# A change to a kernel

A Trainium2 kernel in raw Bass. Each change is traced through the code before it is run; then its result is given, and at the end why.

## The inputs

The reference program's inputs, by name, type and shape:

~~~text
L0_attn_x: float32 [4, 1024, 128]
L0_attn_ln1_w: float32 [128]
L0_attn_ln1_b: float32 [128]
L0_attn_ln2_w: float32 [128]
L0_attn_ln2_b: float32 [128]
L0_attn_time_decay: float32 [128]
L0_attn_time_first: float32 [128]
L0_attn_tmk: float32 [128]
L0_attn_tmv: float32 [128]
L0_attn_tmr: float32 [128]
L0_attn_att_kw: float32 [128, 128]
L0_attn_att_vw: float32 [128, 128]
L0_attn_att_rw: float32 [128, 128]
L0_attn_att_ow: float32 [128, 128]
L0_attn_f_tmk: float32 [128]
L0_attn_f_tmr: float32 [128]
L0_attn_f_kw: float32 [512, 128]
L0_attn_f_rw: float32 [128, 128]
L0_attn_f_vw: float32 [128, 512]
L0_ffn_Wr: float32 [8, 128]
L0_ffn_W1: float32 [8, 512, 128]
L0_ffn_b1: float32 [8, 512]
L0_ffn_W2: float32 [8, 128, 512]
L0_ffn_b2: float32 [8, 128]
~~~

## The kernel

This version passes the check below. Parts that the changes do not touch are left out, as marked.

~~~python
import numpy as np
import concourse.bass as bass
from concourse import mybir
from contextlib import ExitStack
P = 128
BATCH, TIME, CH = 4, 1024, 128
TOK = 512
NT = TOK // P
CHUNKS = BATCH * TIME // TOK
PAIR = TIME // TOK
EXP = 8
HID = 512
HC = HID // P
EPS = 1e-5
NEG_BIG = -1e38
MASKED = -3e38
# ... lines 17 to 31 stand in the diff
    gpsimd=("moe_added",), sync=("out_stored",),
)
def build(nc, x, vec, projs, fk, fv, wr, w1, b1, w2, b2, out):
# ... lines 35 to 37 left out
    with ctx:
        def sb(name, shape, dt=f32):
            return ctx.enter_context(nc.sbuf_tensor(name, shape, dt))
        def sem(name):
            return ctx.enter_context(nc.semaphore(name))
        vec_sb = sb("vec_sb", [P, VECTORS])
        negw = sb("negw", [P, 1])
        proj_sb = sb("proj_sb", [P, len(PROJ), P])
        fk_sb = sb("fk_sb", [P, HID])
        fv_sb = sb("fv_sb", [P, HC, P])
# ... lines 48 to 54 stand in the diff
        rank = sb("rank", [P, EXP])
        neg_half = sb("neg_half", [P, NT])
        x_tok = [sb(f"x_tok{i}", [P, NT, CH]) for i in range(2)]
        xn_tok = [sb(f"xn_tok{i}", [P, NT, CH]) for i in range(2)]
        z_tok = sb("z_tok", [P, NT, CH])
# ... lines 60 to 66 stand in the diff
        ra, rb, rz = sb("ra", [P, NT]), sb("rb", [P, NT]), sb("rz", [P, NT])
        r2 = sb("r2", [P, NT])
        lg = sb("lg", [P, NT, EXP])
# ... lines 70 to 74 left out
        f1, f2 = sb("f1", [P, NT]), sb("f2", [P, NT])
        gap, ed = sb("gap", [P, NT]), sb("ed", [P, NT])
        dn, g1, g2 = sb("dn", [P, NT]), sb("g1", [P, NT]), sb("g2", [P, NT])
# ... lines 78 to 107 stand in the diff
        Y = bank("ps_y")
        A = [bank(f"ps_a{i}") for i in range(4)]
        w_dram = nc.dram_tensor("w_scratch", [CHUNKS, EXP, TOK], f32, kind="Internal").ap()
# ... lines 111 to 119 stand in the diff
            least = n * off + k
            ahead = n if any(name in names for names in AHEAD.values()) else 0
            if isinstance(b, int):
                if PAIR * n * b + least > 0:
                    eng.wait_ge(S[name], PAIR * n * b + least + ahead)
            else:
                assert least + ahead > 0, (name, off, k)
                eng.wait_ge(S[name], b * (PAIR * n) + (least + ahead))
        def signal_ahead(eng, which):
            for name in AHEAD[which]:
                eng.sem_inc(S[name], EVENTS[name])
        def steps(eng, own):
            count = [0]
            def step(ins):
                count[0] += 1
                ins.then_inc(own, 1)
                return count[0]
            def after(n):
                eng.wait_ge(own, n)
# ... lines 139 to 144 left out
        def schedule(eng, slot, restart=None):
# ... lines 146 to 155 left out
            last = CHUNKS // PAIR - 1
# ... lines 157 to 159 left out
        def has(b, off):
            return not isinstance(b, int) or 0 <= PAIR * b + off < CHUNKS
        def bcast(t):
            return t[:].rearrange("p (n o) -> p n o", o=1).to_broadcast([P, NT, EXP])
        block = ctx.enter_context(nc.Block())
        @block.sync
        def _(sp):
# ... lines 167 to 202 stand in the diff
        def _(pe):
            def split_mm(dst, w_h, w_l, a_h, a_l):
                nc.tensor.matmul(dst, w_h, a_h, start=True, stop=False)
                nc.tensor.matmul(dst, w_h, a_l, start=False, stop=False)
                return nc.tensor.matmul(dst, w_l, a_h, start=False, stop=True)
            def up(b, off, e):
# ... lines 209 to 215 stand in the diff
                        until(pe, "gelu_done", b, off - 1, (31, 32, 30)[i])
                    cols = slice(m * P, (m + 1) * P)
                    split_mm(H[i % 3][:], w1_hi[:, e, cols], w1_lo[:, e, cols], x_hi[off % 2][:],
                             x_lo[off % 2][:]).then_inc(S["up_done"], 1)
# ... lines 220 to 228 stand in the diff
                    last = nc.tensor.transpose(dst[:, n * P:(n + 1) * P], src(n), ident[:])
                last.then_inc(S[name], 1)
            def front(b, off):
                until(pe, "norm1", b, off, 1)
                until(pe, "fin_ready", b, off - 2, 1)
# ... lines 234 to 240 stand in the diff
                                    wr_hi[:], wr_lo[:])
                last.then_inc(S["logit_ps"], 1)
            def turn_w(b, off):
                until(pe, "w_ready", b, off, 1)
                for n in range(NT):
# ... lines 246 to 256 stand in the diff
                    nc.tensor.matmul(A[0][:], proj_sb[:, 0, :], xk[:], start=True, stop=True).then_inc(S["k_ps"], 1)
                    until(pe, "relu_done", b, off - 1, HC)
                    nc.tensor.matmul(A[1][:], proj_sb[:, 1, :], xv[:], start=True, stop=True).then_inc(S["v_ps"], 1)
                    if has(b, off + 1):
                        front(b, off + 1)
                if e == 1:
                    until(pe, "k_sb", b, off, 1)
                    nc.tensor.matmul(A[0][:], proj_sb[:, 2, :], xr[:], start=True, stop=True).then_inc(S["r_ps"], 1)
# ... lines 265 to 280 stand in the diff
                    last.then_inc(S["o_ps"], 1)
                if e == 5:
                    until(pe, "norm2", b, off, 1)
                    until(pe, "out_ready", b, off - 1, 1)
                    turn(A[3], lambda n: z2_tok[:, n, :], "h2T_ps")
                if e == 6:
                    until(pe, "mix2", b, off, 1)
                    until(pe, "rt_ready", b, off, 1)
                    nc.tensor.matmul(A[0][:], proj_sb[:, 4, :], xr2[:], start=True, stop=True).then_inc(S["fr_ps"], 1)
                    for j in range(HC):
# ... lines 291 to 300 left out
                        nc.tensor.matmul(A[(1, 2, 3, 1)[j]][:], fk_sb[:, j * P:(j + 1) * P], xk2[:],
                                         start=True, stop=True).then_inc(S["fk_ps"], 1)
                if e == 7:
                    until(pe, "relu_done", b, off, 2)
                    for j in range(HC):
                        until(pe, "kk_ready", b, off, j + 1)
# ... lines 307 to 320 stand in the diff
            turn(A[3], lambda n: fin[:, n * P:(n + 1) * P], "fin_ps")
        @block.scalar
        def _(act):
# ... lines 324 to 338 stand in the diff
                    until(act, name, b, off - 1, 1)
                    nc.scalar.activation(h[1][:, 0:1], h[0][:, TOK:TOK + 1], ACT.Copy)
# ... lines 341 to 346 stand in the diff
                until(act, "ed_arg", b, off, 1)
                nc.scalar.activation(ed[:], gap[:], ACT.Exp).then_inc(S["ed_ready"], 1)
            def take_w(b, off):
                until(act, "wT_ps", b, off, 1)
                until(act, "w_stored", b, off - 1, 16)
                nc.scalar.activation(wT[:], A[1][0:EXP, :], ACT.Copy).then_inc(S["wT_sb"], 1)
            def slot(b, off, e):
# ... lines 354 to 357 left out
                if e == 0:
                    until(act, "k_ps", b, off, 1)
                    until(act, "rw_ready", b, off - 1, 1)
                    nc.scalar.activation(kT[:], A[0][:], ACT.Copy).then_inc(S["k_sb"], 1)
                    until(act, "v_ps", b, off, 1)
                    nc.scalar.activation(vT[:], A[1][:], ACT.Copy).then_inc(S["v_sb"], 1)
                    if has(b, off + 1):
                        front(b, off + 1)
                if e == 2:
                    until(act, "args_ready", b, off, 1)
                    until(act, "r_ps", b, off, 1)
                    nc.scalar.activation(rt[:], A[0][:], ACT.Tanh, scale=0.5).then_inc(S["rt_ready"], 1)
                    nc.scalar.activation(ex[:], ex[:], ACT.Exp).then_inc(S["exp_done"], 1)
# ... lines 371 to 377 left out
                if e == 6:
                    until(act, "fr_ps", b, off, 1)
                    nc.scalar.activation(th[:], A[0][:], ACT.Tanh, scale=0.5).then_inc(S["th_ready"], 1)
                    until(act, "fv_ps", b, off - 1, 1)
                    for j in range(HC + 1):
                        if j < HC:
                            until(act, "fk_ps", b, off, j + 1)
                            nc.scalar.activation(kk[:, j, :], A[(1, 2, 3, 1)[j]][:], ACT.Relu)\
                              .then_inc(S["relu_done"], 1)
                        if j > 0:
# ... lines 388 to 402 stand in the diff
            V = nc.vector
            step, after, restart = steps(dve, dve_step)
            def stats(src, bn, mv, ve, name):
# ... lines 406 to 413 left out
            def normalize(dst, src, mv, r):
                for n in range(NT):
                    last = V.tensor_scalar(dst[:, n, :], src[:, n, :], mv[:, n, 0:1], r[:, n:n + 1],
                                           ALU.subtract, ALU.mult)
                return last
            def front_stats(b, off):
                until(dve, "x_loaded", b, off, 16)
                stats(x_tok[off % 2], bn1, mv1, ve1, "stat1")
            def front_norm(b, off):
                until(dve, "rstd1", b, off, 1)
                until(dve, "h2T_ps", b, off - 2, 1)
                until(dve, "zT_ps", b, off - 1, 1)
# ... lines 426 to 437 stand in the diff
                for dst, mu in outs:
                    last = V.scalar_tensor_tensor(out=dst[:], in0=diff[:], scalar=vec_sb[:, mu:mu + 1], in1=before,
                                                  op0=ALU.mult, op1=ALU.add)
                last.then_inc(S[name], 1)
            def mix1(b, off):
# ... lines 443 to 448 stand in the diff
                after(step(V.tensor_tensor(same[:], src[:], bcast(peak), ALU.is_equal)))
                after(step(V.tensor_tensor(tie_[:], same[:], rank[:].rearrange("p (o e) -> p o e", o=1)
                                           .to_broadcast([P, NT, EXP]), ALU.mult)))
                after(step(V.tensor_reduce(out=f[:], in_=tie_[:], op=ALU.max, axis=AX.X)))
                after(step(V.tensor_tensor(pick[:], tie_[:], bcast(f), ALU.is_equal)))
            def choose(b, off):
                until(dve, "logit_ps", b, off, 1)
                V.tensor_copy(lg[:].rearrange("p n e -> p (n e)"), A[1][:, 0:NT * EXP]).then_inc(S["logit_sb"], 1)
                until(dve, "logit_sb", b, off, 1)
# ... lines 458 to 463 stand in the diff
                until(dve, "ed_ready", b, off, 1)
                after(step(V.tensor_scalar(dn[:], ed[:], 1.0, None, ALU.add)))
                after(step(V.reciprocal(g1[:], dn[:])))
                t = step(V.tensor_tensor(g2[:], ed[:], g1[:], ALU.mult))
                u = step(V.tensor_tensor(wa[:], pick1[:], bcast(g1), ALU.mult))
                after(t)
                v = step(V.tensor_tensor(wb[:], pick2[:], bcast(g2), ALU.mult))
# ... lines 471 to 488 stand in the diff
                V.tensor_tensor(ex[:, E2B, :], kT[:], now, ALU.subtract)
                after(m)
# ... lines 491 to 533 stand in the diff
                until(dve, "th_ready", b, off, 1)
                until(dve, *(("mix1", b, off + 1, 1) if has(b, off + 1) else ("mix2", b, off, 1)))
                after(step(V.scalar_tensor_tensor(out=gated[:], in0=th[:], scalar=1.0, in1=A[2][:],
# ... lines 537 to 565 stand in the diff
                    until(dve, "o_ps", b, off, 1)
                    V.tensor_tensor(x1_tok[:].rearrange("p n c -> p (n c)"), A[2][:],
# ... lines 568 to 609 stand in the diff
            finish_gate(last, 1)
            finish_out(last, 1)
        @block.gpsimd
        def _(pool):
            G = nc.gpsimd
            step, after, restart = steps(pool, pool_step)
            def add_y(b, off, e):
# ... lines 617 to 623 stand in the diff
                until(pool, "norm1", b, off - 1, 1)
                var = mv1[:, :, 1:2].rearrange("p n o -> p (n o)")
                after(step(G.tensor_tensor(ra[:], ve1[:], neg_half[:], ALU.pow)))
                after(step(G.tensor_tensor(rb[:], ra[:], ra[:], ALU.mult)))
                after(step(G.tensor_tensor(rb[:], rb[:], var, ALU.mult)))
# ... lines 629 to 635 stand in the diff
                    add_y(b, off - 1, EXP - 1)
                if e == 3:
# ... lines 638 to 649 stand in the diff
            step(G.memset(ident[:], 0.0))
            after(step(G.memset(rank[:], 0.0)))
            G.affine_select(out=ident[:], in_=ident[:], compare_op=ALU.not_equal, fill=1.0, base=0,
                            pattern=[[-1, P]], channel_multiplier=1).then_inc(const_ready, 1)
# ... lines 654 to 668 stand in the diff
           L0_attn_time_first, L0_attn_tmk, L0_attn_tmv, L0_attn_tmr, L0_attn_att_kw, L0_attn_att_vw,
           L0_attn_att_rw, L0_attn_att_ow, L0_attn_f_tmk, L0_attn_f_tmr, L0_attn_f_kw, L0_attn_f_rw,
# ... lines 671 to 673 left out
    def lay(a):
        return np.ascontiguousarray(a)
    a = np.asarray
    arrays = dict(
# ... lines 678 to 683 left out
        fk=lay(a(L0_attn_f_kw).T),
        fv=lay(a(L0_attn_f_vw).T.reshape(HC, P, CH).transpose(1, 0, 2)),
# ... lines 686 to 692 stand in the diff
    args = [nc.dram_tensor(n, v.shape, mybir.dt.from_np(v.dtype), kind="ExternalInput").ap() for n, v in arrays.items()]
    out = nc.dram_tensor("out", (BATCH * TIME, CH), mybir.dt.float32, kind="ExternalOutput").ap()
# ... lines 695 to 697 left out
~~~

## The check

Each version is built for the chip and then run in the instruction-level simulator with its race detector on. The run must end, and the outputs must be finite and agree with the reference within bounds. A version can fail by a data race, a semaphore race, a deadlock, NaN or inf, wrong values, a read of memory that it has not written, or a refusal by the build. The simulator fills memory that was never written with NaN and refuses most reads of bytes that still belong to an earlier tile.

## Change 1, to the kernel above

~~~diff
--- before.py
+++ after.py
@@ -17,15 +17,24 @@
 (LN1_W, LN1_B, LN2_W, LN2_B, DECAY, FIRST, TMK, TMV, TMR, F_TMK, F_TMR) = range(11)
 VECTORS = 11
 PROJ = ("k", "v", "r", "o", "fr")
+PAIRS = HC // 2
+BY_VECTOR = [[True, True], [True, True], [True, False], [True, False], [True, False], [True, False],
+             [True, True], [True, True]]
+VECTOR_PAIRS = sum(map(sum, BY_VECTOR))
+def pair_count(e, j):
+    flat = [v for row in BY_VECTOR for v in row]
+    n = e * PAIRS + j
+    return sum(v == flat[n] for v in flat[:n + 1])
 EVENTS = dict(
     up_done=EXP * HC, y_done=EXP, k_ps=1, v_ps=1, r_ps=1, xnT_ps=1, zT_ps=1, logit_ps=1, wT_ps=1,
     o_ps=1, h2T_ps=1, fr_ps=1, fk_ps=HC, fv_ps=1, fin_ps=1,
     gelu_done=EXP * HC, k_sb=1, v_sb=1, h1_ready=1, exp_done=1, rt_ready=1, ed_ready=1, wT_sb=1,
-    h2_ready=1, th_ready=1, relu_done=HC, kk_ready=HC,
-    y_taken=EXP, xsplit=2, stat1=1, norm1=1, mix1=1, args_ready=1, logit_sb=1, ed_arg=1, w_ready=1,
-    rw_ready=1, x1_ready=1, stat2=1, norm2=1, mix2=1, fin_ready=1, out_ready=1,
-    moe_added=EXP - 1, rstd1=1, rstd2=1, n2_ready=1, xs_ready=1,
-    x_loaded=16, w_stored=16, w_spread=16, out_stored=16,
+    h2_ready=1, th_ready=1, x_hi_ready=1, act_hi=EXP * PAIRS - VECTOR_PAIRS, relu_done=HC, kk_ready=HC,
+    y_taken=EXP, xsplit=1, dve_lo=VECTOR_PAIRS, stat1=1, norm1=1, mix1=1, args_ready=1, logit_sb=1, ed_arg=1, w_ready=1,
+    rw_ready=1, bb_ready=1, x1_ready=1, stat2=1, norm2=1, mix2=1, fin_ready=1, out_ready=1,
+    moe_added=EXP - 1, rstd1=1, rstd2=1, n2_ready=1, den_ready=1, xs_ready=1,
+    pool_hi=VECTOR_PAIRS, pool_lo=EXP * PAIRS - VECTOR_PAIRS,
+    x_loaded=16, w_stored=16, w_spread_a=16, w_spread_b=16, out_stored=16,
 )
 AHEAD = dict(
     tensor=("fin_ps", "fk_ps", "fv_ps", "o_ps"), vector=("fin_ready", "mix2", "out_ready"),
@@ -48,7 +57,7 @@
         wr_sb = sb("wr_sb", [P, EXP])
         wr_hi, wr_lo = sb("wr_hi", [P, EXP], f32r), sb("wr_lo", [P, EXP], f32r)
         w1_hi, w1_lo = sb("w1_hi", [P, EXP, HID], f32r), sb("w1_lo", [P, EXP, HID], f32r)
-        w2_sb = sb("w2_sb", [P, EXP, HC, P])
+        w2_hi, w2_lo = sb("w2_hi", [P, EXP, HID], f32r), sb("w2_lo", [P, EXP, HID], f32r)
         b1_sb = sb("b1_sb", [P, EXP, HC])
         b2_sb = sb("b2_sb", [P, EXP])
         ident = sb("ident", [P, P])
@@ -60,7 +69,6 @@
         x1_tok = sb("x1_tok", [P, NT, CH])
         z2_tok = z_tok
         xs_tok = sb("xs_tok", [P, NT, CH])
-        out_sb = sb("out_sb", [P, NT, CH])
         bn1, bn2 = sb("bn1", [P, NT, 6]), sb("bn2", [P, NT, 6])
         mv1, mv2 = sb("mv1", [P, NT, 2]), sb("mv2", [P, NT, 2])
         ve1, ve2 = sb("ve1", [P, NT]), sb("ve2", [P, NT])
@@ -78,30 +86,27 @@
         wa, wb = sb("wa", [P, NT, EXP]), sb("wb", [P, NT, EXP])
         w_tok = sb("w_tok", [P, NT, EXP])
         wT = sb("wT", [EXP, TOK])
-        w_bc = [sb(f"w_bc{i}", [P, EXP, TOK]) for i in range(2)]
-        w1_raw = w_bc[1]
+        w_bc = sb("w_bc", [P, EXP, TOK])
         x_hi = [sb(f"x_hi{i}", [P, TOK], f32r) for i in range(2)]
         x_lo = [sb(f"x_lo{i}", [P, TOK], f32r) for i in range(2)]
         h1 = [sb(f"h1_{i}", [P, 1 + TOK]) for i in range(2)]
         h2 = [sb(f"h2_{i}", [P, 1 + TOK]) for i in range(2)]
         dif = sb("dif", [P, TOK])
         xk, xv, xr = (sb(n, [P, TOK]) for n in ("xk", "xv", "xr"))
-        xk2, xr2 = sb("xk2", [P, TOK]), sb("xr2", [P, TOK])
+        xk2, xr2 = xk, xr
         kT, vT = sb("kT", [P, TOK]), sb("vT", [P, TOK])
         rt = kT
-        pp = [sb(f"pp{i}", [P, 1 + TOK]) for i in range(2)]
-        aa = [sb(f"aa{i}", [P, 1 + TOK]) for i in range(2)]
-        bb = [sb(f"bb{i}", [P, 1 + TOK]) for i in range(2)]
+        pp, aa, bb = (sb(n, [P, 1 + TOK]) for n in ("pp", "aa", "bb"))
         ex = sb("ex", [P, 4, TOK])
         E1B, E2B, E1, E2 = range(4)
         n2, num, den, rw = (sb(n, [P, TOK]) for n in ("n2", "num", "den", "rw"))
-        e2v, pm = rw, num
-        th = sb("th", [P, TOK])
-        kk = sb("kk", [P, HC, TOK])
-        g = sb("g", [P, 2, HC, TOK])
+        e2v, th, pm, fin = rw, n2, n2, num
+        kk = ex
+        g_raw = sb("g_raw", [P, HC, TOK])
+        g_hi, g_lo = sb("g_hi", [P, 2, HC, TOK], f32r), sb("g_lo", [P, 2, HC, TOK], f32r)
         y_w = sb("y_w", [P, 2, TOK])
-        moe = sb("moe", [P, 2, TOK])
-        gated, fin = dif, sb("fin", [P, TOK])
+        moe = sb("moe", [P, TOK])
+        gated = dif
         def bank(name):
             return ctx.enter_context(nc.psum_tensor(name, [P, TOK], f32))
         H = [bank(f"ps_h{i}") for i in range(3)]
@@ -111,9 +116,17 @@
         x_t = x.rearrange("(q n p) c -> q p n c", n=NT, p=P)
         out_t = out.rearrange("(q n p) c -> q p n c", n=NT, p=P)
         S = {name: sem(name) for name in EVENTS}
-        x_in, vec_in, w1_in, late_in = sem("x_in"), sem("vec_in"), [sem(f"w1_in{e}") for e in range(EXP)], sem("late_in")
-        const_ready, w1_split, dve_const, negw_ready = sem("const_ready"), sem("w1_split"), sem("dve_const"), sem("negw_ready")
-        w1_hi_ready = sem("w1_hi_ready")
+        vec_in, wr_in, late_in = sem("vec_in"), sem("wr_in"), sem("late_in")
+        const_ready, dve_const, negw_ready = sem("const_ready"), sem("dve_const"), sem("negw_ready")
+        wr_rounded, wr_split = sem("wr_rounded"), sem("wr_split")
+        UNITS = 2 * EXP
+        unit_in = [sem(f"unit_in{u}") for u in range(UNITS)]
+        roundings = sem("roundings")
+        unit_rounded, unit_split = sem("unit_rounded"), sem("unit_split")
+        def unit_raw(u):
+            return ex[:, u % 12, :] if u % 12 < 4 else w_bc[:, u - 4, :]
+        def unit_part(u, w1_part, w2_part):
+            return (w2_part if u % 2 else w1_part)[:, u // 2, :]
         dve_step, pool_step, act_step = sem("dve_step"), sem("pool_step"), sem("act_step")
         def until(eng, name, b, off, k):
             n = EVENTS[name]
@@ -167,36 +180,51 @@
             signal_ahead(sp, "sync")
             sp.dma_start(x_tok[0][:], x_t[0]).then_inc(S["x_loaded"], 16)
             sp.dma_start(vec_sb[:], vec).then_inc(vec_in, 16)
-            sp.dma_start(wr_sb[:], wr).then_inc(vec_in, 16)
-            sp.dma_start(b1_sb[:], b1).then_inc(vec_in, 16)
-            sp.dma_start(b2_sb[:], b2).then_inc(vec_in, 16)
-            for e in range(EXP):
-                sp.dma_start(w1_raw[:, e, :], w1[:, e, :]).then_inc(w1_in[e], 16)
-            def spread(q):
+            sp.dma_start(wr_sb[:], wr).then_inc(wr_in, 16)
+            def load_unit(u):
+                sp.dma_start(unit_raw(u), unit_part(u, w1, w2)).then_inc(unit_in[u], 16)
+            def spread(q, half):
+                name = ("w_spread_a", "w_spread_b")[half]
+                until(sp, "y_taken", 0, q - 1, EXP // 2 * (half + 1))
+                es = slice(half * EXP // 2, (half + 1) * EXP // 2)
+                sp.dma_start(w_bc[:, es, :], w_dram[q:q + 1, es, :].to_broadcast([P, EXP // 2, TOK]))\
+                  .then_inc(S[name], 16)
+            def keep_w(q):
                 until(sp, "wT_sb", 0, q, 1)
                 sp.dma_start(w_dram[q], wT[:]).then_inc(S["w_stored"], 16)
                 until(sp, "w_stored", 0, q, 16)
-                until(sp, "y_taken", 0, q - 2, EXP)
-                if q == 1:
-                    sp.wait_ge(w1_split, EXP + 1)
-                sp.dma_start(w_bc[q % 2][:], w_dram[q:q + 1].to_broadcast([P, EXP, TOK]))\
-                  .then_inc(S["w_spread"], 16)
             def load(q):
                 until(sp, "xs_ready", 0, q - 2, 1)
                 until(sp, "x_loaded", 0, q - 1, 16)
                 sp.dma_start(x_tok[q % 2][:], x_t[q]).then_inc(S["x_loaded"], 16)
             def store(q):
                 until(sp, "out_ready", 0, q, 1)
-                sp.dma_start(out_t[q], out_sb[:]).then_inc(S["out_stored"], 16)
+                sp.dma_start(out_t[q], xs_tok[:]).then_inc(S["out_stored"], 16)
+            for u in range(2):
+                load_unit(u)
+            sp.dma_start(b1_sb[:], b1).then_inc(vec_in, 16)
+            sp.dma_start(b2_sb[:], b2).then_inc(vec_in, 16)
+            for u in range(2, 12):
+                load_unit(u)
             load(1)
-            spread(0)
+            for u in range(12, UNITS):
+                sp.wait_ge(unit_split, u - 12 + 1)
+                load_unit(u)
+            keep_w(0)
+            sp.wait_ge(unit_split, 8)
+            spread(0, 0)
+            sp.wait_ge(unit_split, 12)
+            spread(0, 1)
             for q in range(CHUNKS):
                 if q > 0:
                     store(q - 1)
                 if q + 1 < CHUNKS:
-                    spread(q + 1)
+                    keep_w(q + 1)
+                    spread(q + 1, 0)
                 if q + 2 < CHUNKS:
                     load(q + 2)
+                if q + 1 < CHUNKS:
+                    spread(q + 1, 1)
             store(CHUNKS - 1)
             until(sp, "out_stored", 0, CHUNKS - 1, 16)
         @block.tensor
@@ -209,7 +237,7 @@
                 for m in range(HC):
                     i = HC * e + m
                     if i == 0:
-                        until(pe, "xsplit", b, off, 2)
+                        until(pe, "xsplit", b, off, 1)
                     if i >= 3:
                         until(pe, "gelu_done", b, off, i - 2)
                     else:
@@ -220,9 +248,13 @@
             def down(b, off, e):
                 until(pe, "y_taken", b, off, e)
                 for m in range(HC):
-                    until(pe, "gelu_done", b, off, HC * e + m + 1)
-                    last = nc.tensor.matmul(Y[:], w2_sb[:, e, m, :], g[:, e % 2, m, :],
-                                            start=(m == 0), stop=(m == HC - 1))
+                    if m % 2 == 0:
+                        j = m // 2
+                        until(pe, "dve_lo" if BY_VECTOR[e][j] else "pool_lo", b, off, pair_count(e, j))
+                    w_h, w_l = (t[:, e, m * P:(m + 1) * P] for t in (w2_hi, w2_lo))
+                    nc.tensor.matmul(Y[:], w_h, g_hi[:, e % 2, m, :], start=(m == 0), stop=False)
+                    nc.tensor.matmul(Y[:], w_h, g_lo[:, e % 2, m, :], start=False, stop=False)
+                    last = nc.tensor.matmul(Y[:], w_l, g_hi[:, e % 2, m, :], start=False, stop=(m == HC - 1))
                 last.then_inc(S["y_done"], 1)
             def turn(dst, src, name):
                 for n in range(NT):
@@ -234,7 +266,7 @@
                 turn(A[2], lambda n: xn_tok[off % 2][:, n, :], "xnT_ps")
                 turn(A[3], lambda n: z_tok[:, n, :], "zT_ps")
             def router(b, off):
-                until(pe, "xsplit", b, off, 2)
+                until(pe, "xsplit", b, off, 1)
                 for n in range(NT):
                     cols = slice(n * P, (n + 1) * P)
                     last = split_mm(A[1][:, n * EXP:(n + 1) * EXP], x_hi[off % 2][:, cols], x_lo[off % 2][:, cols],
@@ -246,11 +278,25 @@
                     last = nc.tensor.transpose(A[1][0:EXP, n * P:(n + 1) * P], w_tok[:, n, :], ident[:])
                 last.then_inc(S["wT_ps"], 1)
             def slot(b, off, e):
+                first = isinstance(b, int) and PAIR * b + off == 0 and e < 2
+                if first:
+                    pe.wait_ge(unit_split, 2 * (e + 1) + 1)
                 if e + 1 < EXP:
                     up(b, off, e + 1)
                 elif has(b, off + 1):
                     up(b, off + 1, 0)
+                if e == 1 and not (isinstance(b, int) and PAIR * b + off == 0):
+                    if has(b, off + 1):
+                        until(pe, "h1_ready", b, off + 1, 1)
+                    until(pe, "fin_ready", b, off - 1, 1)
+                    turn(A[3], lambda n: fin[:, n * P:(n + 1) * P], "fin_ps")
+                if first:
+                    pe.wait_ge(unit_split, 2 * e + 2)
                 down(b, off, e)
+                if first and e == 0:
+                    pe.wait_ge(late_in, 16 * 3)
+                if first and e == 1:
+                    pe.wait_ge(unit_split, UNITS)
                 if e == 0:
                     until(pe, "mix1", b, off, 1)
                     until(pe, "th_ready", b, off - 1, 1)
@@ -265,16 +311,12 @@
                     if has(b, off + 1):
                         until(pe, "v_sb", b, off, 1)
                         router(b, off + 1)
-                        until(pe, "h1_ready", b, off + 1, 1)
-                    if not (isinstance(b, int) and PAIR * b + off == 0):
-                        until(pe, "fin_ready", b, off - 1, 1)
-                        turn(A[3], lambda n: fin[:, n * P:(n + 1) * P], "fin_ps")
                 if e == 3 and has(b, off + 1):
                     turn_w(b, off + 1)
                 if e == 4:
                     until(pe, "rw_ready", b, off, 1)
                     if has(b, off + 1):
-                        until(pe, "xsplit", b, off + 1, 2)
+                        until(pe, "xsplit", b, off + 1, 1)
                     for n in range(NT):
                         last = nc.tensor.matmul(A[2][:, n * P:(n + 1) * P], rw[:, n * P:(n + 1) * P], proj_sb[:, 3, :],
                                                 start=True, stop=True)
@@ -307,14 +349,13 @@
                         last = nc.tensor.matmul(A[2][:], fv_sb[:, j, :], kk[:, j, :], start=(j == 0), stop=(j == HC - 1))
                     last.then_inc(S["fv_ps"], 1)
             signal_ahead(pe, "tensor")
-            pe.wait_ge(const_ready, 4)
+            pe.wait_ge(const_ready, 2)
             front(0, 0)
-            pe.wait_ge(w1_split, 1)
+            pe.wait_ge(unit_split, 1)
+            up(0, 0, 0)
+            pe.wait_ge(wr_split, 1)
             router(0, 0)
             turn_w(0, 0)
-            pe.wait_ge(w1_split, EXP + 1)
-            up(0, 0, 0)
-            pe.wait_ge(late_in, 16 * 4)
             schedule(pe, slot)
             last = CHUNKS // PAIR - 1
             until(pe, "fin_ready", last, 1, 1)
@@ -324,15 +365,25 @@
             act.dma_start(proj_sb[:], projs).then_inc(late_in, 16)
             act.dma_start(fk_sb[:], fk).then_inc(late_in, 16)
             act.dma_start(fv_sb[:], fv).then_inc(late_in, 16)
-            act.dma_start(w2_sb[:], w2).then_inc(late_in, 16)
             def gelu(b, off, e):
+                def round_pair(j):
+                    until(act, "gelu_done", b, off, HC * e + 2 * j + 2)
+                    until(act, "y_done", b, off, e - 1)
+                    nc.scalar.activation(g_hi[:, e % 2, 2 * j:2 * j + 2, :], g_raw[:, 2 * j:2 * j + 2, :], ACT.Copy)\
+                      .then_inc(S["act_hi"], 1)
                 for m in range(HC):
                     i = HC * e + m
+                    if m % 2 == 0:
+                        before, j = (e - 1) % EXP, m // 2
+                        until(act, "dve_lo" if BY_VECTOR[before][j] else "pool_lo", b, off if e else off - 1,
+                              pair_count(before, j))
                     until(act, "up_done", b, off, i + 1)
-                    if m == 0:
-                        until(act, "y_done", b, off, e - 1)
-                    nc.scalar.activation(g[:, e % 2, m, :], H[i % 3][:], ACT.Gelu,
+                    nc.scalar.activation(g_raw[:, m, :], H[i % 3][:], ACT.Gelu,
                                          bias=b1_sb[:, e, m:m + 1]).then_inc(S["gelu_done"], 1)
+                    if m == 2 and not BY_VECTOR[e][0]:
+                        round_pair(0)
+                if not BY_VECTOR[e][1]:
+                    round_pair(1)
             def scaled(b, off, h, src, w_col, b_col, name, freed):
                 until(act, freed, b, off - 1, 1)
                 if off % 2 == 1:
@@ -341,6 +392,9 @@
                 nc.scalar.activation(h[off % 2][:, 1:1 + TOK], src, ACT.Identity, bias=vec_sb[:, b_col:b_col + 1],
                                      scale=vec_sb[:, w_col:w_col + 1]).then_inc(S[name], 1)
             def front(b, off):
+                until(act, "xnT_ps", b, off, 1)
+                until(act, "up_done", b, off - 2, EXP * HC)
+                nc.scalar.activation(x_hi[off % 2][:], A[2][:], ACT.Copy).then_inc(S["x_hi_ready"], 1)
                 until(act, "zT_ps", b, off, 1)
                 scaled(b, off, h1, A[3][:], LN1_W, LN1_B, "h1_ready", "mix1")
             def exp_gap(b, off):
@@ -388,15 +442,15 @@
                             until(act, "relu_done", b, off, j)
                             nc.scalar.activation(kk[:, j - 1, :], kk[:, j - 1, :], ACT.Square)\
                               .then_inc(S["kk_ready"], 1)
-            act.wait_ge(vec_in, 16 * 4)
+            act.wait_ge(vec_in, 16 * 3)
             nc.scalar.activation(negw[:], vec_sb[:, DECAY:DECAY + 1], ACT.Exp).then_inc(act_step, 1)
             act.wait_ge(act_step, 1)
             nc.scalar.activation(negw[:], negw[:], ACT.Copy, scale=-1.0).then_inc(negw_ready, 1)
-            act.wait_ge(dve_const, 5)
+            act.wait_ge(dve_const, 2)
             front(0, 0)
+            gelu(0, 0, 0)
             exp_gap(0, 0)
             take_w(0, 0)
-            gelu(0, 0, 0)
             schedule(act, slot)
         @block.vector
         def _(dve):
@@ -426,12 +480,16 @@
                 normalize(xn_tok[off % 2], x_tok[off % 2], mv1, ra)
                 normalize(z_tok, x_tok[off % 2], mv1, rz).then_inc(S["norm1"], 1)
             def split_x(b, off):
-                until(dve, "xnT_ps", b, off, 1)
-                until(dve, "up_done", b, off - 2, EXP * HC)
-                V.tensor_copy(x_hi[off % 2][:], A[2][:]).then_inc(S["xsplit"], 1)
-                until(dve, "xsplit", b, off, 1)
+                until(dve, "x_hi_ready", b, off, 1)
                 V.tensor_tensor(x_lo[off % 2][:], A[2][:], x_hi[off % 2][:].bitcast(f32), ALU.subtract)\
                  .then_inc(S["xsplit"], 1)
+            def split_g(b, off, e, j):
+                if not BY_VECTOR[e][j]:
+                    return
+                until(dve, "pool_hi", b, off, pair_count(e, j))
+                part = slice(2 * j, 2 * j + 2)
+                V.tensor_tensor(g_lo[:, e % 2, part, :], g_raw[:, part, :], g_hi[:, e % 2, part, :].bitcast(f32),
+                                ALU.subtract).then_inc(S["dve_lo"], 1)
             def mixes(h, diff, outs, name):
                 now, before = h[:, 1:1 + TOK], h[:, 0:TOK]
                 after(step(V.tensor_tensor(diff[:], now, before, ALU.subtract)))
@@ -443,6 +501,7 @@
                 until(dve, "h1_ready", b, off, 1)
                 until(dve, "r_ps", b, off - 1, 1)
                 until(dve, "mix2", b, off - 1, 1)
+                until(dve, "fk_ps", b, off - 1, HC)
                 mixes(h1[off % 2], dif, ((xk, TMK), (xv, TMV), (xr, TMR)), "mix1")
             def first_best(src, peak, same, tie_, f, pick):
                 after(step(V.tensor_reduce(out=peak[:], in_=src[:], op=ALU.max, axis=AX.X)))
@@ -458,6 +517,7 @@
                 first_best(lg, m1, eq, tie, f1, pick1)
                 after(step(V.scalar_tensor_tensor(out=lg2[:], in0=pick1[:], scalar=MASKED, in1=lg[:],
                                                   op0=ALU.mult, op1=ALU.add)))
+            def choose_second(b, off):
                 first_best(lg2, m2, eq2, tie2, f2, pick2)
                 V.tensor_tensor(gap[:], m2[:], m1[:], ALU.subtract).then_inc(S["ed_arg"], 1)
             def weigh(b, off):
@@ -471,18 +531,19 @@
                 after(v)
                 until(dve, "wT_ps", b, off - 1, 1)
                 V.tensor_tensor(w_tok[:], wa[:], wb[:], ALU.add).then_inc(S["w_ready"], 1)
+            half_step = [0]
+            def state_max(b, off):
+                until(dve, "k_sb", b, off, 1)
+                until(dve, "rw_ready", b, off - 1, 1)
+                for t, start in ((pp, NEG_BIG), (aa, 0.0), (bb, 0.0)):
+                    s = step(V.tensor_copy(t[:, 0:1], t[:, TOK:TOK + 1]) if off % 2 else V.memset(t[:, 0:1], start))
+                after(s)
+                half_step[0] = step(V.tensor_tensor_scan(
+                    pp[:, 1:1 + TOK], negw[:, 0:1].to_broadcast([P, TOK]), kT[:], pp[:, 0:1], ALU.add, ALU.max))
             def state_args(b, off):
-                i = off % 2
-                before, now = pp[i][:, 0:TOK], pp[i][:, 1:1 + TOK]
+                before, now = pp[:, 0:TOK], pp[:, 1:1 + TOK]
                 u = vec_sb[:, FIRST:FIRST + 1]
-                until(dve, "k_sb", b, off, 1)
-                if i:
-                    step(V.tensor_copy(pp[1][:, 0:1], pp[0][:, TOK:TOK + 1]))
-                    step(V.tensor_copy(aa[1][:, 0:1], aa[0][:, TOK:TOK + 1]))
-                    after(step(V.tensor_copy(bb[1][:, 0:1], bb[0][:, TOK:TOK + 1])))
-                s = step(V.tensor_tensor_scan(now, negw[:, 0:1].to_broadcast([P, TOK]), kT[:], pp[i][:, 0:1],
-                                              ALU.add, ALU.max))
-                after(s)
+                after(half_step[0])
                 m = step(V.scalar_tensor_tensor(out=pm[:], in0=kT[:], scalar=u, in1=before, op0=ALU.add, op1=ALU.max))
                 V.scalar_tensor_tensor(out=ex[:, E1B, :], in0=before, scalar=negw[:, 0:1], in1=now,
                                        op0=ALU.add, op1=ALU.subtract)
@@ -491,43 +552,44 @@
                 V.tensor_tensor(ex[:, E1, :], before, pm[:], ALU.subtract)
                 V.scalar_tensor_tensor(out=ex[:, E2, :], in0=kT[:], scalar=u, in1=pm[:],
                                        op0=ALU.add, op1=ALU.subtract).then_inc(S["args_ready"], 1)
-            sums_step = [0]
-            def scan_sums(b, off):
-                i = off % 2
+            def scan_weights(b, off):
                 until(dve, "exp_done", b, off, 1)
                 until(dve, "v_sb", b, off, 1)
                 until(dve, "o_ps", b, off - 1, 1)
-                t = step(V.tensor_tensor(e2v[:], ex[:, E2B, :], vT[:], ALU.mult))
-                u = step(V.tensor_tensor_scan(bb[i][:, 1:1 + TOK], ex[:, E1B, :], ex[:, E2B, :], bb[i][:, 0:1],
-                                              ALU.mult, ALU.add))
-                after(t)
-                v = step(V.tensor_tensor_scan(aa[i][:, 1:1 + TOK], ex[:, E1B, :], e2v[:], aa[i][:, 0:1],
-                                              ALU.mult, ALU.add))
-                after(u)
-                w = step(V.tensor_tensor(den[:], ex[:, E1, :], bb[i][:, 0:TOK], ALU.mult))
-                after(v)
-                step(V.tensor_tensor(num[:], ex[:, E1, :], aa[i][:, 0:TOK], ALU.mult))
-                after(w)
-                sums_step[0] = step(V.tensor_tensor(den[:], den[:], ex[:, E2, :], ALU.add))
+                V.tensor_tensor_scan(bb[:, 1:1 + TOK], ex[:, E1B, :], ex[:, E2B, :], bb[:, 0:1],
+                                     ALU.mult, ALU.add).then_inc(S["bb_ready"], 1)
+                half_step[0] = step(V.tensor_tensor(e2v[:], ex[:, E2B, :], vT[:], ALU.mult))
+            def scan_values(b, off):
+                after(half_step[0])
+                after(step(V.tensor_tensor_scan(aa[:, 1:1 + TOK], ex[:, E1B, :], e2v[:], aa[:, 0:1],
+                                                ALU.mult, ALU.add)))
+                half_step[0] = step(V.tensor_tensor(num[:], ex[:, E1, :], aa[:, 0:TOK], ALU.mult))
+            HALVES = (slice(0, TOK // 2), slice(TOK // 2, TOK))
             def receptance(b, off):
                 until(dve, "rt_ready", b, off, 1)
                 until(dve, "n2_ready", b, off, 1)
-                after(sums_step[0])
-                after(step(V.tensor_tensor(num[:], num[:], n2[:], ALU.add)))
-                t = step(V.scalar_tensor_tensor(out=num[:], in0=rt[:], scalar=1.0, in1=num[:],
-                                                op0=ALU.add, op1=ALU.mult))
-                after(step(V.reciprocal(den[:], den[:])))
-                V.scalar_tensor_tensor(out=rw[:], in0=num[:], scalar=0.5, in1=den[:], op0=ALU.mult, op1=ALU.mult).then_inc(S["rw_ready"], 1)
+                after(half_step[0])
+                t = step(V.tensor_tensor(num[:], num[:], n2[:], ALU.add))
+                until(dve, "den_ready", b, off, 1)
+                step(V.reciprocal(den[:, HALVES[0]], den[:, HALVES[0]]))
+                after(t)
+                half_step[0] = step(V.scalar_tensor_tensor(out=num[:], in0=rt[:], scalar=1.0, in1=num[:],
+                                                           op0=ALU.add, op1=ALU.mult))
+            def receptance_rest(b, off):
+                t = step(V.reciprocal(den[:, HALVES[1]], den[:, HALVES[1]]))
+                after(t)
+                V.scalar_tensor_tensor(out=rw[:], in0=num[:], scalar=0.5, in1=den[:], op0=ALU.mult, op1=ALU.mult)\
+                 .then_inc(S["rw_ready"], 1)
             def take_y(b, off, e):
-                if e == 0:
-                    until(dve, "w_spread", b, off, 16)
+                if e % (EXP // 2) == 0:
+                    until(dve, ("w_spread_a", "w_spread_b")[e // (EXP // 2)], b, off, 16)
                 until(dve, "y_done", b, off, e + 1)
                 if e == 2:
                     until(dve, "moe_added", b, off - 1, EXP - 1)
                 if e >= 3:
                     until(dve, "moe_added", b, off, e - 2)
-                dst = moe[:, off % 2, :] if e == 0 else y_w[:, e % 2, :]
-                V.scalar_tensor_tensor(out=dst, in0=Y[:], scalar=b2_sb[:, e:e + 1], in1=w_bc[off % 2][:, e, :],
+                dst = moe[:] if e == 0 else y_w[:, e % 2, :]
+                V.scalar_tensor_tensor(out=dst, in0=Y[:], scalar=b2_sb[:, e:e + 1], in1=w_bc[:, e, :],
                                        op0=ALU.add, op1=ALU.mult).then_inc(S["y_taken"], 1)
             def finish_gate(b, off):
                 until(dve, "fv_ps", b, off, 1)
@@ -537,29 +599,29 @@
                                                   op0=ALU.add, op1=ALU.mult)))
                 until(dve, "moe_added", b, off, EXP - 1)
                 until(dve, "fin_ps", b, off - 1, 1)
-                V.scalar_tensor_tensor(out=fin[:], in0=gated[:], scalar=0.5, in1=moe[:, off % 2, :],
+                V.scalar_tensor_tensor(out=fin[:], in0=gated[:], scalar=0.5, in1=moe[:],
                                        op0=ALU.mult, op1=ALU.add).then_inc(S["fin_ready"], 1)
             def finish_out(b, off):
                 until(dve, "fin_ps", b, off, 1)
                 until(dve, "xs_ready", b, off, 1)
-                until(dve, "out_stored", b, off - 1, 16)
-                V.tensor_tensor(out_sb[:].rearrange("p n c -> p (n c)"), A[3][:],
+                V.tensor_tensor(xs_tok[:].rearrange("p n c -> p (n c)"), A[3][:],
                                 xs_tok[:].rearrange("p n c -> p (n c)"), ALU.add).then_inc(S["out_ready"], 1)
             def slot(b, off, e):
                 first = isinstance(b, int) and PAIR * b + off == 0
+                ahead = has(b, off + 1)
+                nxt = (b, off, e + 1) if e + 1 < EXP else (b, off + 1, 0) if ahead else None
                 if e == 0 and not first:
                     finish_gate(b, off - 1)
                 if e == 1:
-                    if has(b, off + 1):
+                    if ahead:
                         split_x(b, off + 1)
-                    state_args(b, off)
-                if e == 2:
-                    if has(b, off + 1):
-                        choose(b, off + 1)
+                    state_max(b, off)
+                if e == 2 and ahead:
+                    choose(b, off + 1)
                 if e == 3:
-                    if has(b, off + 1):
+                    if ahead:
                         weigh(b, off + 1)
-                    scan_sums(b, off)
+                    scan_weights(b, off)
                 if e == 4:
                     receptance(b, off)
                 if e == 5:
@@ -568,42 +630,67 @@
                                     xn_tok[off % 2][:].rearrange("p n c -> p (n c)"), ALU.add).then_inc(S["x1_ready"], 1)
                     until(dve, "x1_ready", b, off, 1)
                     stats(x1_tok, bn2, mv2, ve2, "stat2")
+                if e == 6:
+                    until(dve, "h2_ready", b, off, 1)
+                    until(dve, "r_ps", b, off, 1)
+                    until(dve, "fin_ready", b, off - 1, 1)
+                    mixes(h2[off % 2], dif, ((xr2, F_TMR), (xk2, F_TMK)), "mix2")
+                if e == 7 and ahead:
+                    mix1(b, off + 1)
+                if nxt:
+                    split_g(*nxt, 0)
+                if e == 1:
+                    state_args(b, off)
+                if e == 2 and ahead:
+                    choose_second(b, off + 1)
+                if e == 3:
+                    scan_values(b, off)
+                if e == 4:
+                    receptance_rest(b, off)
+                if e == 5:
                     until(dve, "rstd2", b, off, 1)
-                    if has(b, off + 1):
+                    if ahead:
                         until(dve, "zT_ps", b, off + 1, 1)
                     normalize(z2_tok, x1_tok, mv2, r2).then_inc(S["norm2"], 1)
-                if e == 6:
-                    until(dve, "h2_ready", b, off, 1)
-                    until(dve, "fk_ps", b, off - 1, HC)
-                    until(dve, "fin_ready", b, off - 1, 1)
-                    mixes(h2[off % 2], dif, ((xr2, F_TMR), (xk2, F_TMK)), "mix2")
-                    if has(b, off + 1):
-                        mix1(b, off + 1)
+                if e == 6 and has(b, off + 2):
+                    front_stats(b, off + 2)
                 if e == 7 and has(b, off + 2):
-                    front_stats(b, off + 2)
                     front_norm(b, off + 2)
-                take_y(b, off, e)
+                if nxt:
+                    split_g(*nxt, 1)
                 if e == 1 and not first:
                     finish_out(b, off - 1)
+                take_y(b, off, e)
+            def split_unit(u):
+                dve.wait_ge(unit_rounded, u + 1)
+                V.tensor_tensor(unit_part(u, w1_lo, w2_lo), unit_raw(u), unit_part(u, w1_hi, w2_hi).bitcast(f32),
+                                ALU.subtract).then_inc(unit_split, 1)
             signal_ahead(dve, "vector")
-            for t in (h1[0], h2[0], aa[0], bb[0]):
+            for t in (h1[0], h2[0]):
                 V.memset(t[:, 0:1], 0.0).then_inc(dve_const, 1)
-            V.memset(pp[0][:, 0:1], NEG_BIG).then_inc(dve_const, 1)
-            dve.wait_ge(dve_const, 5)
             front_stats(0, 0)
+            dve.wait_ge(wr_rounded, 1)
+            V.tensor_tensor(wr_lo[:], wr_sb[:], wr_hi[:].bitcast(f32), ALU.subtract).then_inc(wr_split, 1)
             front_norm(0, 0)
-            dve.wait_ge(w1_hi_ready, 1)
-            V.tensor_tensor(wr_lo[:], wr_sb[:], wr_hi[:].bitcast(f32), ALU.subtract).then_inc(w1_split, 1)
+            split_unit(0)
             split_x(0, 0)
+            split_unit(1)
             choose(0, 0)
+            choose_second(0, 0)
+            split_unit(2)
+            split_unit(3)
             weigh(0, 0)
-            for e in range(EXP):
-                dve.wait_ge(w1_hi_ready, e + 2)
-                V.tensor_tensor(w1_lo[:, e, :], w1_raw[:, e, :], w1_hi[:, e, :].bitcast(f32), ALU.subtract)\
-                 .then_inc(w1_split, 1)
+            split_g(0, 0, 0, 0)
+            split_g(0, 0, 0, 1)
+            for u in range(4, 8):
+                split_unit(u)
             mix1(0, 0)
+            for u in range(8, 12):
+                split_unit(u)
             front_stats(0, 1)
             front_norm(0, 1)
+            for u in range(12, UNITS):
+                split_unit(u)
             dve.wait_ge(negw_ready, 1)
             schedule(dve, slot, restart)
             last = CHUNKS // PAIR - 1
@@ -617,7 +704,7 @@
                 until(pool, "y_taken", b, off, e + 1)
                 if e > 1:
                     until(pool, "moe_added", b, off, e - 1)
-                G.tensor_tensor(moe[:, off % 2, :], moe[:, off % 2, :], y_w[:, e % 2, :], ALU.add)\
+                G.tensor_tensor(moe[:], moe[:], y_w[:, e % 2, :], ALU.add)\
                  .then_inc(S["moe_added"], 1)
             def roots1(b, off):
                 until(pool, "stat1", b, off, 1)
@@ -629,7 +716,20 @@
                 after(step(G.tensor_scalar(rb[:], rb[:], EPS, None, ALU.add)))
                 after(step(G.tensor_tensor(rb[:], rb[:], neg_half[:], ALU.pow)))
                 G.tensor_tensor(rz[:], ra[:], rb[:], ALU.mult).then_inc(S["rstd1"], 1)
+            def round_g(b, off, e, j):
+                part = slice(2 * j, 2 * j + 2)
+                if BY_VECTOR[e][j]:
+                    until(pool, "gelu_done", b, off, HC * e + 2 * j + 2)
+                    until(pool, "y_done", b, off, e - 1)
+                    pool.sem_inc(roundings, 1)
+                    G.tensor_scalar(g_hi[:, e % 2, part, :], g_raw[:, part, :], 1.0, None, ALU.mult)\
+                     .then_inc(S["pool_hi"], 1)
+                else:
+                    until(pool, "act_hi", b, off, pair_count(e, j))
+                    G.tensor_tensor(g_lo[:, e % 2, part, :], g_raw[:, part, :], g_hi[:, e % 2, part, :].bitcast(f32),
+                                    ALU.subtract).then_inc(S["pool_lo"], 1)
             def slot(b, off, e):
+                nxt = (b, off, e + 1) if e + 1 < EXP else (b, off + 1, 0) if has(b, off + 1) else None
                 if e >= 2:
                     add_y(b, off, e - 1)
                 elif e == 0 and not (isinstance(b, int) and PAIR * b + off == 0):
@@ -638,12 +738,21 @@
                     until(pool, "exp_done", b, off, 1)
                     until(pool, "v_sb", b, off, 1)
                     G.tensor_tensor(n2[:], ex[:, E2, :], vT[:], ALU.mult).then_inc(S["n2_ready"], 1)
+                if nxt:
+                    round_g(*nxt, 0)
+                if e == 3:
+                    until(pool, "bb_ready", b, off, 1)
+                    after(step(G.tensor_tensor(den[:], ex[:, E1, :], bb[:, 0:TOK], ALU.mult)))
+                    G.tensor_tensor(den[:], den[:], ex[:, E2, :], ALU.add).then_inc(S["den_ready"], 1)
                 if e == 5:
                     until(pool, "stat2", b, off, 1)
                     G.tensor_tensor(r2[:], ve2[:], neg_half[:], ALU.pow).then_inc(S["rstd2"], 1)
-                    until(pool, "out_ready", b, off - 1, 1)
+                if nxt:
+                    round_g(*nxt, 1)
+                if e == 5:
+                    until(pool, "out_stored", b, off - 1, 16)
                     G.tensor_tensor(xs_tok[:], x_tok[off % 2][:], x1_tok[:], ALU.add).then_inc(S["xs_ready"], 1)
-                if e == 7 and has(b, off + 2):
+                if e == 6 and has(b, off + 2):
                     roots1(b, off + 2)
             signal_ahead(pool, "gpsimd")
             t = step(G.memset(neg_half[:], -0.5))
@@ -654,15 +763,18 @@
             for e in range(EXP):
                 last = G.memset(rank[:, e:e + 1], float(EXP - e))
             last.then_inc(const_ready, 1)
-            pool.wait_ge(const_ready, 2)
+            pool.wait_ge(wr_in, 16)
+            G.tensor_scalar(wr_hi[:], wr_sb[:], 1.0, None, ALU.mult).then_inc(wr_rounded, 1)
             roots1(0, 0)
-            pool.wait_ge(vec_in, 16 * 4)
-            G.tensor_scalar(wr_hi[:], wr_sb[:], 1.0, None, ALU.mult).then_inc(w1_hi_ready, 1)
-            pool.sem_inc(const_ready, 2)
-            for e in range(EXP):
-                pool.wait_ge(w1_in[e], 16)
-                G.tensor_scalar(w1_hi[:, e, :], w1_raw[:, e, :], 1.0, None, ALU.mult).then_inc(w1_hi_ready, 1)
-            roots1(0, 1)
+            for u in range(UNITS):
+                if u == 4:
+                    round_g(0, 0, 0, 0)
+                    round_g(0, 0, 0, 1)
+                pool.wait_ge(unit_in[u], 16)
+                G.tensor_scalar(unit_part(u, w1_hi, w2_hi), unit_raw(u), 1.0, None, ALU.mult)\
+                 .then_inc(unit_rounded, 1)
+                if u == 9:
+                    roots1(0, 1)
             schedule(pool, slot, restart)
             add_y(CHUNKS // PAIR - 1, 1, EXP - 1)
 def kernel(L0_attn_x, L0_attn_ln1_w, L0_attn_ln1_b, L0_attn_ln2_w, L0_attn_ln2_b, L0_attn_time_decay,
@@ -686,7 +798,7 @@
         wr=lay(a(L0_ffn_Wr).T),
         w1=lay(a(L0_ffn_W1).transpose(2, 0, 1)),
         b1=lay(a(L0_ffn_b1).reshape(EXP, HC, P).transpose(2, 0, 1)),
-        w2=lay(a(L0_ffn_W2).transpose(0, 2, 1).reshape(EXP, HC, P, CH).transpose(2, 0, 1, 3)),
+        w2=lay(a(L0_ffn_W2).transpose(0, 2, 1).reshape(EXP, HC, P, CH).transpose(2, 0, 1, 3).reshape(P, EXP, HID)),
         b2=lay(a(L0_ffn_b2).T),
     )
     nc = bacc.Bacc("TRN2", target_bir_lowering=False, num_devices=1)
~~~

### Trace

1. The hunks in order.
 - Constants: `PAIRS`, `BY_VECTOR` and `pair_count`. New events are `x_hi_ready`, `act_hi`, `dve_lo`, `pool_hi`, `pool_lo`, `bb_ready`, `den_ready` and `w_spread_a/b`. `xsplit` drops to 1.
 - Buffers: `w2_hi/w2_lo`, `g_raw`, `g_hi/g_lo`, and single `w_bc`, `moe`, `pp`, `aa`, `bb`. `out_sb` goes. Aliases are `xk2, xr2 = xk, xr`, `e2v, th, pm, fin = rw, n2, n2, num` and `kk = ex`.
 - Semaphores: `unit_in[16]`, `unit_rounded`, `unit_split`, `wr_in`, `wr_rounded`, `wr_split`, `roundings`.
 - Sync: weights load as 16 units through `ex` and `w_bc`; spreads come in halves.
 - Tensor: `down` takes three products; the `fin` transpose at e == 1 moves ahead of `down`; startup is reordered.
 - Scalar: writes `x_hi`, `g_raw` and some of `g_hi`.
 - Vector: `split_g`, `split_unit`, halved steps, new startup.
 - GpSimd: `round_g`, `den`, unit roundings with `roots1(0, 1)` inside the loop.
 - Host: `w2` is reshaped to (P, EXP, HID).

2. Does `BY_VECTOR` agree with the counts? The rows hold 2+2+1+1+1+1+2+2 = 12 True of 16, so `dve_lo` and `pool_hi` are 12 per chunk, `act_hi` and `pool_lo` 4. `pair_count(0,0)` = 1, `pair_count(2,1)` = 1 (first False), `pair_count(7,1)` = 12. These close against `EVENTS`.

3. Does SBUF hold it? Split weights 65536, `g_hi/g_lo` 32768, `w_bc` 16384, token tiles 14336, `ex` 8192, `g_raw` 8192, `x_hi/x_lo` 8192, `h1/h2` 8208, `pp/aa/bb` 6156, `n2..rw` 8192, `xk/xv/xr` 6144, `kT/vT` 4096, `y_w`+`moe` 6144, `dif`+`wT` 4096, `proj`+`fk`+`fv` 6656, with about 2.8 KB of small tiles. The sum is about 206,000 bytes. The Trainium skill (SBUF page) gives about 208 KiB usable, 212,992 bytes. It fits.

4. Are the staging slots safe? `unit_raw(u)` gives `ex` 0..3 for u = 0..3, `w_bc` 0..7 for u = 4..11 and `ex` 0..3 again for u = 12..15. The reload waits `unit_split >= u - 11`, so u = 12 waits for 1, the split of unit 0. `spread(0, 0)` fills `w_bc` 0..3 after `unit_split >= 8`, and `spread(0, 1)` fills 4..7 after 12. Every reuse follows the split of the unit it overwrites.

5. Are the aliases safe? `pm` is `n2`, not `num`, so `state_args` at e = 1 does not touch `fin` while TensorE transposes it. `num` is next written in `scan_values` at e = 3, after `finish_out` waited on `fin_ps`. `kk` over `ex` follows `mix2`, issued after `den_ready` and `n2_ready` were awaited; the next write of `ex` follows `finish_gate`'s `fv_ps`. `mix1` over `xk/xr` waits `fk_ps`, and `mix2` waits `r_ps`. These close.

6. Is the bare `pool.sem_inc(roundings, 1)` a fault? No printed line waits on `roundings`, so nothing can be misled by it.

7. Startup on TensorE and ScalarE. TensorE does `front(0, 0)`, waits `unit_split >= 1`, and `up(0, 0, 0)` waits `xsplit` 1. Its m = 3 needs `gelu_done` 1. ScalarE runs `front(0, 0)` and then `gelu(0, 0, 0)`, so this advances. The router waits `wr_split`, issued by VectorE before `front_norm(0, 0)`. `choose(0, 0)` gets `logit_ps`. `weigh` waits `ed_ready`, which ScalarE gives after its gelu. This part moves.

8. Startup on GpSimd. After `wr_hi` and `roots1(0, 0)` the loop rounds u = 0, 1, 2, 3. At u == 4 it runs `round_g(0, 0, 0, 0)` and `(…, 1)`, waiting on `gelu_done` 2 and 4, both reachable from step 7. Then units 4 to 9 are rounded and `unit_rounded` reaches 10. The tail of that trip is `if u == 9: roots1(0, 1)`.

9. What does `roots1(0, 1)` wait for? Its first line is `until(pool, "stat1", b, off, 1)`. With n = 1, b = 0, off = 1, least is 1·1 + 1 = 2, and `stat1` is not in the printed `AHEAD` names of any engine: tensor and vector are listed, gpsimd has `moe_added`, sync has `out_stored`. GpSimd therefore waits `stat1 >= 2`. Only `front_stats` passes the name "stat1"; the body of `stats` is left out, but `EVENTS` gives one increment per chunk. `front_stats(0, 0)` supplies the first, so the second must come from `front_stats(0, 1)`.

10. Where does VectorE issue `front_stats(0, 1)`? The order is `split_g` twice, `for u in range(4, 8): split_unit(u)`, `mix1(0, 0)`, `for u in range(8, 12): split_unit(u)`, then `front_stats(0, 1)`. `split_unit(u)` opens with `dve.wait_ge(unit_rounded, u + 1)`. For u = 8 it needs 9, for u = 9 it needs 10; both are met. For u = 10 it needs `unit_rounded >= 11`.

11. Can the eleventh rounding happen? Only GpSimd's loop increments `unit_rounded`, one per unit, and unit 10 is after `roots1(0, 1)` in its program. GpSimd sits at `stat1 >= 2` with `unit_rounded` = 10, while VectorE sits at `unit_rounded >= 11` with `stat1` = 1. Each needed increment lies behind the other's wait. The cycle is closed and depends on no timing or DMA arrival.

12. Could an earlier wait or another engine break it? `mix1(0, 0)` needs only `h1_ready`, and its off − 1 waits are skipped because least is not positive. No other engine increments either semaphore. In the passing code GpSimd finished all its w1 roundings before `roots1(0, 1)`, so VectorE reached `front_stats(0, 1)`; moving the call to u == 9 without moving VectorE's statistics ahead of units 10 and 11 makes the ring.

13. Remaining places. `take_y` at e = 0 overwrites the single `moe` soon after `finish_gate` reads it, both on VectorE. `state_args(0, 0)` overwrites `ex` after `split_unit(15)` read it on the same queue. Both are write-after-read on one in-order engine, and the Trainium skill's VectorE page warns only of same-engine read-after-write. Both come after the point where VectorE stops, so neither can be met first. `const_ready` reaches 2 and `vec_in` 48, matching their waits.

14. Weighing: the ring between `unit_rounded >= 11` and `stat1 >= 2` is certain on every schedule and is met during startup, before chunk 0's slots on VectorE. The write-after-read doubts are only possible and lie later. The forecast is that the run stops with VectorE and GpSimd waiting on each other.

Verdict before the run: it deadlocks (chance of passing: 3 in 100).

### Result

The version deadlocked.

~~~text
DeadlockException: Deadlock detected!
simulate(): machine quiescent with 33 timeline(s) still parked — deadlock:
  core 0 I-1756: parked on SemWait { wait: SyncWait { sync_type: semaphore, id: 105, ant_name: Some("xnT_ps"), wait_mode: sem_ge_imm, wait_value: Some(2), wait_reg: None }, receive_overhead_ns: 8 }
  core 0 I-258: parked on SemWait { wait: SyncWait { sync_type: semaphore, id: 133, ant_name: Some("norm1"), wait_mode: sem_ge_imm, wait_value: Some(2), wait_reg: None }, receive_overhead_ns: 29 }
  core 0 I-2612: parked on SemWait { wait: SyncWait { sync_type: semaphore, id: 185, ant_name: Some("unit_rounded"), wait_mode: sem_ge_imm, wait_value: Some(11), wait_reg: None }, receive_overhead_ns: 7 }
[cut]
~~~

## Trying a fix

Steps 9 to 11 found it: VectorE's `unit_rounded` wait for 11 is printed; GpSimd's `stat1` wait for 2 falls in the cut. The `norm1` and `xnT_ps` waits for 2 follow. Calling `roots1(0, 1)` after unit 11 lets VectorE reach its statistics and leaves its order alone.

~~~diff
--- before.py
+++ after.py
@@ -774,5 +774,5 @@
                 G.tensor_scalar(unit_part(u, w1_hi, w2_hi), unit_raw(u), 1.0, None, ALU.mult)\
                  .then_inc(unit_rounded, 1)
-                if u == 9:
+                if u == 11:
                     roots1(0, 1)
             schedule(pool, slot, restart)
~~~

After unit 11 `unit_rounded` is 12, so VectorE splits units 8 to 11 and issues `front_stats(0, 1)`, which brings `stat1` to 2. GpSimd then gives `rstd1`, `front_norm(0, 1)` proceeds, and units 12 to 15 follow. No count or buffer changes. The remaining risk is a fault in the slots that startup hid, among the new aliases or left-out lines; the printed waits appear to order them, so a pass is likely. Chance of passing: 84 in 100.

The patched version failed with a data race.

~~~text
RaceCondition: Single-core race (core 0)
WRITE(moe) without proper synchronization with prior op READ(moe) which is DVE instruction #177, but this WRITE is only synchronized with DVE instructions through #176.
Prior Instruction I-2917 : DVE TensorScalarPtr wait:S[fin_ps]>=R[DVE_tmp_2739] out=[dt.float32@num_set:[[512, 128], [1, 512]]] in=[dt.float32@dif_set:[[512, 128], [1, 512]], 0.5, dt.float32@moe_set:[[512, 128], [1, 512]]] op0=AluOpType.mult reverse0=False op1=AluOpType.add reverse1=False apply_transpose=False is_tensor_scalar_addr=False is_scalar_tensor_tensor=True is_tensor_tensor_scan=False negate_second_output=False  update:S[fin_ready]++1
[cut]
~~~

### A second try, on top of the first

The first fault is gone; a race that it hid shows. The prior instruction, DVE #177, reads `dif`, 0.5 and `moe` and increments `fin_ready`: `finish_gate`'s last operation. The cut message does not name the writer, but `take_y` at e == 0 is the only VectorE line that writes `moe`. Its waits, `w_spread_a` and `y_done`, order it only through #176. Between the two stand `split_g` calls, whose `pool_hi` waits do not cover `fin_ready`. Change 1 set this off by replacing `moe[:, off % 2, :]` with one `moe`; step 13 excused it by queue order, which the check does not accept. The write needs `fin_ready` of the chunk before. Waiting right before it keeps the single buffer and leaves the two `split_g` calls free. The other printed buffer reuses on VectorE already have a covering wait.

~~~diff
--- before.py
+++ after.py
@@ -589,4 +589,6 @@
                 if e >= 3:
                     until(dve, "moe_added", b, off, e - 2)
+                if e == 0:
+                    until(dve, "fin_ready", b, off - 1, 1)
                 dst = moe[:] if e == 0 else y_w[:, e % 2, :]
                 V.scalar_tensor_tensor(out=dst, in0=Y[:], scalar=b2_sb[:, e:e + 1], in1=w_bc[:, e, :],
~~~

`finish_gate(b, off - 1)` is issued earlier on the same queue, so the wait cannot deadlock, and it makes the read complete before `moe` is overwritten. Chunk 0 skips it, since its count is not positive; later counts include the signal given ahead. No space changes. Reuses of `dif`, `num`, `n2`, `ex` and `xs_tok` seem ordered by `mix1`, `fin_ps`, `args_ready`, `fv_ps` and `out_stored`, but a further hidden race in later chunks remains possible. Chance of passing: 80 in 100.

The patched version passed the check.

The run confirms both edits together: startup gets past the ring, and `moe` is overwritten after a counted `fin_ready`. One sentence of the second try is loose: `w_spread_a` and `y_done` are not what orders the write through #176. The operation just before the read is the one on `gated`, most likely #176, and `finish_gate` awaits it with `after(step(...))`; no later wait before the write covers #177. GpSimd also writes `moe`, in `add_y`, but in the next chunk it does so behind a `y_taken` count that VectorE gives after that read. The patched version was not run on a chip. The patch cures both faults and keeps the single `moe`. Rounding of units 10 and 11 no longer waits behind `roots1(0, 1)`, which now starts later. The `fin_ready` wait could also stand at the end of `finish_gate`, but then the two `split_g` calls would wait as well.

## Why change 1 failed

The deciding rule for the deadlock comes from the code: each increment needed lies behind the other engine's wait in program order. A chip would hang as well; the Trainium skill's page on hangs names an unsatisfiable set of semaphore waits as a cause. The earlier kernel had `roots1(0, 1)` after all of GpSimd's w1 roundings, so VectorE could finish its splits and reach its statistics.

The rule for the race comes from the check: an overwrite by a compute instruction has to be ordered after a compute instruction's read of the same bytes by a wait or an explicit drain, also when both stand in one engine's queue. Before the change `moe[:, off % 2, :]` put neighbouring chunks in different halves, so the first write of a chunk did not touch the half that `finish_gate` had just read.

The trace in hindsight. Steps 8 to 11 decided the deadlock, and they hold. Step 9 rested on the left-out body of `stats` for the increment, backed by `stat1=1` in `EVENTS`. Step 13 left two doubts open. The first, over `moe`, was a fault: the second run stopped on it once the ring was gone, and the patched version passes with the `fin_ready` wait. Step 13 was right that the deadlock comes before it, but queue order did not excuse it for the check. The overwrite of `ex` by `state_args(0, 0)` stands unchanged in the patched version, which passes: the `after` waits in `state_max` and `state_args` count steps that stand later in VectorE's queue than `split_unit(15)`, so they cover its read.

To carry over. When startup work is interleaved by unit on two engines, take each call placed inside one engine's loop, write down the counter it leaves at that point, and check that the other engine issues the awaited signal before it waits for a higher count. When a change turns a double buffer into a single one, look for the wait that orders each overwrite after the last read, also within one engine.
